# A change to a kernel

A Trainium2 kernel in raw Bass. Each change is traced through the code before it is run; then its result is given, and at the end why.

## The inputs

The reference program's inputs, by name, type and shape:

~~~text
x: float32 [64, 128, 128]
adj: float32 [64, 128, 128]
nodemask: bool [64, 128]
L0_gnn_W: float32 [128, 128]
L0_gnn_b: float32 [128]
L1_gnn_W1: float32 [256, 128]
L1_gnn_b1: float32 [128]
L1_gnn_W2: float32 [128, 128]
L1_gnn_b2: float32 [128]
L1_gnn_gamma: float32 [128]
L1_gnn_beta: float32 [128]
L2_gnn_theta: float32 [128, 128]
L2_gnn_bias: float32 [128]
L3_gnn_W1: float32 [128, 128]
L3_gnn_b1: float32 [128]
L3_gnn_W2: float32 [128, 128]
L3_gnn_b2: float32 [128]
L3_gnn_eps: float32 [1]
~~~

## The kernel

This version passes the check below.

~~~python
from contextlib import ExitStack
import concourse.bass as bass
from concourse import mybir
F32 = mybir.dt.float32
BF16 = mybir.dt.bfloat16
F16 = mybir.dt.float16
U8 = mybir.dt.uint8
ALU = mybir.AluOpType
ACT = mybir.ActivationFunctionType
AX = mybir.AxisListType
P = 128
GRAPHS = 64
EPS = 1e-5
NB = 4
CW = NB * P
SLOTS = 2
ROUNDS = GRAPHS // (NB * SLOTS)
CHUNKS = GRAPHS // NB
UG = 8
GW = UG * P
GROUPS = GRAPHS * P // UG
RING = 4
ITERS = GROUPS // RING
GPG = P // UG
QUAD = 4
QUADS = P // QUAD
PARTS = 3
DVE_UNITS = 1
ACT_UNITS = UG - DVE_UNITS
AHEAD = 3
SZ = 64.0
SW = 64.0
def gnn_stack(nc, x, adj, nodemask, w0, b0, w1, b1, w2, b2, gamma, beta, theta, bias2,
              w31, b31, w32, b32, eps3, out):
    a_scratch = nc.dram_tensor("a_scratch", [GRAPHS, PARTS, P, P], BF16, kind="Internal").ap()
    with ExitStack() as ctx:
        def sb(name, shape, dt=F32):
            return ctx.enter_context(nc.sbuf_tensor(name, shape, dt))
        def sem(name):
            return ctx.enter_context(nc.semaphore(name))
        X = sb("X", [P, GRAPHS * P])
        ADJT = sb("ADJT", [P, GRAPHS * P])
        NAT = sb("NAT", [P, GRAPHS * P])
        BT = sb("BT", [P, GRAPHS * P])
        S = sb("S", [P, GRAPHS])
        DINV = sb("DINV", [P, GRAPHS])
        DSQ = sb("DSQ", [P, GRAPHS])
        MASK = sb("MASK", [P, GRAPHS])
        W0 = sb("W0", [P, P]); W1A = sb("W1A", [P, P]); W1B = sb("W1B", [P, P]); W2 = sb("W2", [P, P])
        W2C = sb("W2C", [P, P])
        NW2C = sb("NW2C", [P, P])
        TH = sb("TH", [P, P]); W31 = sb("W31", [P, P]); W32 = sb("W32", [P, P])
        B0R = sb("B0R", [P, P]); B2R = sb("B2R", [P, P]); BETAR = sb("BETAR", [P, P])
        BIAS2R = sb("BIAS2R", [P, P]); B32R = sb("B32R", [P, P])
        B2C = sb("B2C", [P, P])
        B1 = sb("B1", [P, 1]); NB1 = sb("NB1", [P, 1]); B31 = sb("B31", [P, 1])
        GAM = sb("GAM", [P, 1]); E3 = sb("E3", [P, 1]); E3P1 = sb("E3P1", [P, 1]); EPSC = sb("EPSC", [P, 1])
        MEANS = sb("MEANS", [P, 4])
        IDENT = sb("IDENT", [P, P])
        GAMS = sb("GAMS", [P, 1])
        DIAGE = sb("DIAGE", [P, P])
        NHALF = sb("NHALF", [P, UG])
        MRAW = sb("MRAW", [GRAPHS, P], U8); MROW = sb("MROW", [GRAPHS, P])
        SEL = sb("SEL", [P, QUADS, P], BF16)
        def slots(name, shape, dt=F32):
            return [sb(f"{name}{c}", shape, dt) for c in range(SLOTS)]
        ADJ = slots("ADJ", [P, NB, P])
        H = slots("H", [P, NB, P])
        TT = slots("TT", [P, NB, P])
        T1 = slots("T1", [P, NB, P])
        AF = slots("AF", [P, NB, P])
        APART = slots("APART", [P, NB, PARTS, P], BF16)
        ST = slots("ST", [P, NB, 6]); MV = slots("MV", [P, NB, 2])
        SD = slots("SD", [P, NB]); RS = slots("RS", [P, NB]); NM = slots("NM", [P, NB])
        RSD = slots("RSD", [P, NB]); NMD = slots("NMD", [P, NB])
        HID = sb("HID", [P, RING, UG, P])
        AROWS = sb("AROWS", [P, 2, QUAD * P], BF16)
        ZH = sb("ZH", [P, RING, UG, P], F16)
        ZL = sb("ZL", [P, RING, UG, P], F16)
        JUNK = [t[:].rearrange("p b l -> p (b l)").bitcast(BF16).rearrange("p (u l) -> p u l", l=P) for t in AF]
        STZ = sb("STZ", [P, RING, DVE_UNITS, 6])
        VAR = sb("VAR", [P, RING, UG, 2])
        VE = sb("VE", [P, RING, UG]); RSTD = sb("RSTD", [P, RING, UG]); W32F = sb("W32F", [P, RING, UG])
        W16 = sb("W16", [P, RING, UG, 2], F16)
        PS = ctx.enter_context(nc.psum_tensor("PS", [P, 8, 512], F32))
        def bank(c, k):
            return PS[:, 4 * c + k, :].rearrange("p (b l) -> p b l", b=NB)
        def chunk(t, n):
            return t[:, bass.ds(n * CW, CW)].rearrange("p (b l) -> p b l", b=NB)
        def graph_at(base):
            if isinstance(base, int):
                return base * RING // GPG
            return nc.s_assert_within(base >> 2, 0, GRAPHS - 1,
                                      skip_runtime_bounds_check_because="base is below ITERS")
        def rows4(t):
            return t[:, :].rearrange("p (o l) -> p o l", o=1).broadcast_to([P, NB, P])
        def cols4(t, n):
            return t[:, bass.ds(n * NB, NB)].rearrange("p (b o) -> p b o", o=1).broadcast_to([P, NB, P])
        weights_in = sem("weights_in"); passed = sem("passed")
        const_step = sem("const_step"); pool_const = sem("pool_const"); ident_ready = sem("ident_ready")
        setup_step = sem("setup_step"); setup_done = sem("setup_done")
        mask_turned = sem("mask_turned")
        loaded = [sem(f"loaded{c}") for c in range(SLOTS)]
        reloaded = [sem(f"reloaded{c}") for c in range(SLOTS)]
        a_stored = [sem(f"a_stored{c}") for c in range(SLOTS)]
        out_stored = [sem(f"out_stored{c}") for c in range(SLOTS)]
        class Norm:
            def __init__(self, n):
                self.stats, self.var, self.std, self.rstd, self.scale, self.scaled, self.h = (
                    sem(f"ln{n}_{s}") for s in ("stats", "var", "std", "rstd", "scale", "scaled", "h"))
        ln = [Norm(n) for n in range(4)]
        adj_turned = sem("adj_turned"); adjt_kept = sem("adjt_kept"); rowsum = sem("rowsum")
        l0_agg = sem("l0_agg"); l0_agg_copied = sem("l0_agg_copied"); l0_out = sem("l0_out")
        l0_biased = sem("l0_biased"); x1_ready = sem("x1_ready")
        h_turned = sem("h_turned"); h_turned_copied = sem("h_turned_copied")
        ab_ready = sem("ab_ready"); na_kept = sem("na_kept"); b_kept = sem("b_kept")
        a_prod = sem("a_prod"); a_full = sem("a_full"); a_part0 = sem("a_part0")
        a_rest = sem("a_rest"); a_part1 = sem("a_part1"); a_part2 = sem("a_part2")
        rows_in = sem("rows_in"); hid_ready = sem("hid_ready"); z_ready = sem("z_ready")
        zl_ready = sem("zl_ready")
        act_used = sem("act_used")
        bn_done = sem("bn_done"); var_ready = sem("var_ready")
        weight_step = sem("weight_step"); weight_ready = sem("weight_ready")
        ring_free = sem("ring_free"); u_free = sem("u_free")
        deg_ready = sem("deg_ready"); deg_root = sem("deg_root"); dinv_ready = sem("dinv_ready")
        beta_prod = sem("beta_prod"); beta_added = sem("beta_added"); u_scaled = sem("u_scaled"); u_turned = sem("u_turned")
        x2_ready = sem("x2_ready"); bias_added = sem("bias_added")
        l2_agg = sem("l2_agg"); l2_agg_copied = sem("l2_agg_copied"); l2_out = sem("l2_out")
        l2_normed = sem("l2_normed"); x3_ready = sem("x3_ready")
        l3_agg = sem("l3_agg"); l3_agg_copied = sem("l3_agg_copied"); l3_mid = sem("l3_mid")
        l3_relu = sem("l3_relu"); l3_out = sem("l3_out"); l3_biased = sem("l3_biased")
        l3_masked = sem("l3_masked"); x4_ready = sem("x4_ready")
        WEIGHT_LOADS = 17
        def wait_apart(eng, semaphore, count):
            eng.wait_ge(semaphore, count)
            eng.sem_inc(passed, 1)
        block = ctx.enter_context(nc.Block())
        @block.sync
        def _(sp):
            def column(v):
                return v.rearrange("(p o) -> p o", o=1)
            def everywhere(v):
                return v.rearrange("(o l) -> o l", o=1).broadcast_to([P, P])
            def load(n, c):
                sp.dma_start(chunk(X, n), x[bass.ds(n * NB, NB)].rearrange("b n f -> n b f")).then_inc(loaded[c], 16)
                sp.dma_start(ADJ[c][:], adj[bass.ds(n * NB, NB)].rearrange("b n f -> n b f")).then_inc(loaded[c], 16)
            def store_a(n, c):
                sp.wait_ge(a_part2, n + 1)
                sp.dma_start(a_scratch[bass.ds(n * NB, NB)].rearrange("b t i l -> i (b t) l"),
                             APART[c][:].rearrange("p b t l -> p (b t) l")).then_inc(a_stored[c], 16)
            for c in range(SLOTS):
                load(c, c)
                sp.sem_inc(a_stored[c], 16)
            for dst, src in ((W0, w0), (W1A, w1[0:P]), (W1B, w1[P:2 * P]), (W2, w2), (TH, theta),
                             (W31, w31), (W32, w32), (B0R, everywhere(b0)), (B2R, everywhere(b2)),
                             (BETAR, everywhere(beta)), (BIAS2R, everywhere(bias2)), (B32R, everywhere(b32)),
                             (B1, column(b1)), (B31, column(b31)), (GAM, column(gamma)),
                             (E3, eps3.rearrange("(o l) -> o l", o=1).broadcast_to([P, 1])), (MRAW, nodemask)):
                sp.dma_start(dst[:], src).then_inc(weights_in, 16)
            with sp.Fori(1, ROUNDS) as r:
                for c in range(SLOTS):
                    sp.wait_ge(adj_turned, r * SLOTS + (c + 1 - SLOTS))
                    sp.wait_ge(rowsum, r * SLOTS + (c + 1 - SLOTS))
                    load(r * SLOTS + c, c)
                for c in range(SLOTS):
                    store_a((r - 1) * SLOTS + c, c)
            for c in range(SLOTS):
                store_a((ROUNDS - 1) * SLOTS + c, c)
            for c in range(SLOTS):
                sp.wait_ge(a_stored[c], 16 * (ROUNDS + 1))
            def load_rows(b, slot):
                sp.dma_start(AROWS[0:PARTS * QUADS, slot, :],
                             a_scratch[b].rearrange("t (q s) l -> (t q) (s l)", s=QUAD)).then_inc(rows_in, 16)
            load_rows(0, 0)
            sp.wait_ge(rows_in, 16)
            load_rows(1, 1)
            with sp.Fori(1, GRAPHS // 2) as t:
                for k in range(2):
                    sp.wait_ge(rows_in, t * 32 + 16 * k)
                    sp.wait_ge(z_ready, t * (4 * GPG) + 2 * GPG * (k - 1))
                    load_rows(t * 2 + k, k)
            def reload(n, c):
                sp.dma_start(ADJ[c][:], adj[bass.ds(n * NB, NB)].rearrange("b n f -> n b f")).then_inc(reloaded[c], 16)
            def store_out(n, c):
                sp.wait_ge(x4_ready, n + 1)
                sp.dma_start(out[bass.ds(n * NB, NB)].rearrange("b n f -> n b f"), chunk(X, n)).then_inc(out_stored[c], 16)
            for c in range(SLOTS):
                reload(c, c)
            with sp.Fori(1, ROUNDS) as r:
                for c in range(SLOTS):
                    sp.wait_ge(l3_agg, r * SLOTS + (c + 1 - SLOTS))
                    reload(r * SLOTS + c, c)
                for c in range(SLOTS):
                    store_out((r - 1) * SLOTS + c, c)
            for c in range(SLOTS):
                store_out((ROUNDS - 1) * SLOTS + c, c)
            for c in range(SLOTS):
                sp.wait_ge(out_stored[c], 16 * ROUNDS)
        @block.gpsimd
        def _(pool):
            nc.gpsimd.memset(IDENT[:], 0.0).then_inc(const_step, 1)
            nc.gpsimd.memset(SEL[:], 0.0).then_inc(const_step, 1)
            nc.gpsimd.memset(AROWS[:], 0.0).then_inc(pool_const, 1)
            nc.gpsimd.memset(NHALF[:], -0.5).then_inc(pool_const, 1)
            nc.gpsimd.memset(EPSC[:], EPS).then_inc(pool_const, 1)
            pool.wait_ge(const_step, 2)
            nc.gpsimd.affine_select(out=IDENT[:], in_=IDENT[:], compare_op=ALU.not_equal, fill=1.0, base=0,
                                    pattern=[[-1, P]], channel_multiplier=1).then_inc(ident_ready, 1)
            for t in range(PARTS):
                pool.wait_ge(const_step, 2 + t)
                nc.gpsimd.affine_select(out=SEL[:], in_=SEL[:], compare_op=ALU.not_equal, fill=1.0, base=-QUADS * t,
                                        pattern=[[-1, QUADS], [0, P]], channel_multiplier=1).then_inc(const_step, 1)
            pool.wait_ge(adjt_kept, CHUNKS)
            pool.wait_ge(pool_const, 3)
            with pool.Fori(0, ITERS) as it:
                for s in range(RING):
                    g1 = it * RING + (s + 1)
                    pool.wait_ge(act_used, it * (2 * RING) + 2 * (s + 1))
                    wait_apart(pool, var_ready, g1)
                    nc.gpsimd.tensor_scalar(VE[:, s], VAR[:, s, :, 1], 1.0 / (SZ * SZ * SW * SW), EPS / (SW * SW),
                                            ALU.mult, ALU.add).then_inc(weight_step, 1)
                    pool.wait_ge(weight_step, it * (3 * RING) + (3 * s + 1))
                    nc.gpsimd.tensor_tensor(RSTD[:, s], VE[:, s], NHALF[:], ALU.pow).then_inc(weight_step, 1)
                    pool.wait_ge(weight_step, it * (3 * RING) + (3 * s + 2))
                    turned = ADJT[:, bass.ds(it * (RING * UG) + s * UG, UG)]
                    nc.gpsimd.tensor_tensor(W32F[:, s], RSTD[:, s], turned, ALU.mult)
                    nc.gpsimd.tensor_tensor(W16[:, s, :, 0], RSTD[:, s], turned, ALU.mult).then_inc(weight_step, 1)
                    pool.wait_ge(weight_step, it * (3 * RING) + (3 * s + 3))
                    nc.gpsimd.tensor_tensor(W16[:, s, :, 1], W32F[:, s], W16[:, s, :, 0],
                                            ALU.subtract).then_inc(weight_ready, 1)
            with pool.Fori(0, ROUNDS) as r:
                for c in range(SLOTS):
                    n = r * SLOTS + c
                    if c == 0:
                        pool.wait_ge(rowsum, CHUNKS)
                    nc.gpsimd.tensor_tensor(T1[c][:], rows4(BETAR), cols4(S, n), ALU.mult).then_inc(beta_prod, 1)
                for c in range(SLOTS):
                    n = r * SLOTS + c
                    pool.wait_ge(beta_prod, n + 1)
                    nc.gpsimd.tensor_tensor(chunk(X, n), chunk(X, n), T1[c][:], ALU.add).then_inc(beta_added, 1)
                for c in range(SLOTS):
                    n = r * SLOTS + c
                    wait_apart(pool, ln[2].h, n + 1)
                    nc.gpsimd.tensor_tensor(chunk(X, n), chunk(X, n), rows4(BIAS2R), ALU.add).then_inc(bias_added, 1)
                pool.wait_ge(x4_ready, r * SLOTS + SLOTS)
        @block.scalar
        def _(act):
            def norm_std(L, c, n):
                act.wait_ge(L.var, n + 1)
                nc.scalar.activation(SD[c][:], MV[c][:, :, 1], ACT.Sqrt, bias=EPSC[:, 0:1]).then_inc(L.std, 1)
            def norm_relu(L, c, n, rs, nm, ready):
                wait_apart(act, ready, n + 1)
                for b in range(NB):
                    ins = nc.scalar.activation(H[c][:, b, :], X[:, bass.ds(n * CW + b * P, P)], ACT.Relu,
                                               bias=nm[c][:, b:b + 1], scale=rs[c][:, b:b + 1])
                ins.then_inc(L.h, 1)
            act.wait_ge(pool_const, 3)
            act.wait_ge(setup_done, 1)
            with act.Fori(0, ROUNDS) as r:
                for c in range(SLOTS):
                    n = r * SLOTS + c
                    act.wait_ge(adj_turned, n + 1)
                    nc.scalar.activation(chunk(ADJT, n), bank(c, 0), ACT.Copy).then_inc(adjt_kept, 1)
                for c in range(SLOTS):
                    norm_std(ln[0], c, r * SLOTS + c)
                for c in range(SLOTS):
                    norm_relu(ln[0], c, r * SLOTS + c, RS, NM, ln[0].scale)
                for c in range(SLOTS):
                    n = r * SLOTS + c
                    act.wait_ge(l0_agg, n + 1)
                    nc.scalar.activation(TT[c][:], bank(c, 1), ACT.Copy).then_inc(l0_agg_copied, 1)
                for c in range(SLOTS):
                    norm_std(ln[1], c, r * SLOTS + c)
                for c in range(SLOTS):
                    norm_relu(ln[1], c, r * SLOTS + c, RS, NM, ln[1].scale)
                for c in range(SLOTS):
                    n = r * SLOTS + c
                    act.wait_ge(h_turned, n + 1)
                    nc.scalar.activation(TT[c][:], bank(c, 3), ACT.Copy).then_inc(h_turned_copied, 1)
                for c in range(SLOTS):
                    n = r * SLOTS + c
                    act.wait_ge(ab_ready, n + 1)
                    nc.scalar.activation(H[c][:], bank(c, 0), ACT.Identity, bias=NB1[:, 0:1], scale=-1.0)
                    nc.scalar.activation(chunk(NAT, n), bank(c, 0), ACT.Identity, bias=NB1[:, 0:1],
                                         scale=-1.0).then_inc(na_kept, 1)
                for c in range(SLOTS):
                    n = r * SLOTS + c
                    act.wait_ge(a_full, n + 1)
                    act.wait_ge(a_stored[c], r * 16 + 16)
                    nc.scalar.activation(APART[c][:, :, 0, :], AF[c][:], ACT.Copy).then_inc(a_part0, 1)
                for c in range(SLOTS):
                    n = r * SLOTS + c
                    act.wait_ge(a_rest, n + 1)
                    nc.scalar.activation(APART[c][:, :, 1, :], T1[c][:], ACT.Copy).then_inc(a_part1, 1)
            with act.Fori(0, ITERS) as it:
                for s in range(RING):
                    zb = 2 * (s % 2)
                    act.wait_ge(z_ready, it * (2 * RING) + 2 * (s + 1))
                    act.wait_ge(ring_free, it * RING + (s + 1))
                    nc.scalar.activation(ZH[:, s].rearrange("p u l -> p (u l)"),
                                         PS[:, zb:zb + 2, :].rearrange("p a l -> p (a l)"), ACT.Copy)
                    for u in range(ACT_UNITS):
                        ins = nc.scalar.activation(JUNK[s % 2][:, u, :], PS[:, zb + u // QUAD, (u % QUAD) * P:(u % QUAD + 1) * P],
                                                   ACT.Square, scale=float(P) ** -0.5,
                                                   accum_out=VAR[:, s, u, 1:2])
                        if u in (QUAD - 1, ACT_UNITS - 1):
                            ins.then_inc(act_used, 1)
            act.wait_ge(deg_ready, 1)
            nc.scalar.activation(DSQ[:], DINV[:], ACT.Sqrt).then_inc(deg_root, 1)
            act.wait_ge(u_free, GROUPS // 2 + 2)
            with act.Fori(0, ROUNDS) as r:
                for c in range(SLOTS):
                    n = r * SLOTS + c
                    nc.scalar.activation(AF[c][:], chunk(NAT, n), ACT.Copy, scale=GAMS[:, 0:1]).then_inc(u_scaled, 1)
                for c in range(SLOTS):
                    norm_std(ln[2], c, r * SLOTS + c)
                for c in range(SLOTS):
                    norm_relu(ln[2], c, r * SLOTS + c, RSD, NMD, ln[2].scaled)
                for c in range(SLOTS):
                    n = r * SLOTS + c
                    act.wait_ge(l2_agg, n + 1)
                    nc.scalar.activation(TT[c][:], bank(c, 1), ACT.Copy).then_inc(l2_agg_copied, 1)
                for c in range(SLOTS):
                    norm_std(ln[3], c, r * SLOTS + c)
                for c in range(SLOTS):
                    norm_relu(ln[3], c, r * SLOTS + c, RS, NM, ln[3].scale)
                for c in range(SLOTS):
                    n = r * SLOTS + c
                    act.wait_ge(l3_agg, n + 1)
                    nc.scalar.activation(TT[c][:], bank(c, 3), ACT.Copy).then_inc(l3_agg_copied, 1)
                for c in range(SLOTS):
                    n = r * SLOTS + c
                    act.wait_ge(l3_mid, n + 1)
                    nc.scalar.activation(AF[c][:], bank(c, 0), ACT.Relu, bias=B31[:, 0:1]).then_inc(l3_relu, 1)
                act.wait_ge(l3_out, r * SLOTS + SLOTS)
        @block.vector
        def _(dve):
            def norm_stats(L, c, n):
                for b in range(NB):
                    ins = nc.vector.bn_stats(ST[c][:, b, :], X[:, bass.ds(n * CW + b * P, P)])
                ins.then_inc(L.stats, 1)
            def norm_var(L, c, n):
                wait_apart(dve, L.stats, n + 1)
                for b in range(NB):
                    ins = nc.vector.bn_aggr(MV[c][:, b, :], ST[c][:, b, :])
                ins.then_inc(L.var, 1)
            def norm_rstd(L, c, n):
                dve.wait_ge(L.std, n + 1)
                nc.vector.reciprocal(RS[c][:], SD[c][:]).then_inc(L.rstd, 1)
            def norm_shift(L, c, n):
                dve.wait_ge(L.rstd, n + 1)
                nc.vector.scalar_tensor_tensor(out=NM[c][:], in0=MV[c][:, :, 0], scalar=-1.0, in1=RS[c][:],
                                               op0=ALU.mult, op1=ALU.mult).then_inc(L.scale, 1)
            dve.wait_ge(weights_in, 16 * WEIGHT_LOADS)
            nc.vector.tensor_reduce(MEANS[:, 0:1], W2[:], AX.X, ALU.add)
            nc.vector.tensor_reduce(MEANS[:, 1:2], B2R[:], AX.X, ALU.add)
            nc.vector.tensor_scalar(NB1[:], B1[:], -1.0, None, ALU.mult)
            nc.vector.tensor_copy(MROW[:], MRAW[:])
            nc.vector.tensor_scalar(E3P1[:], E3[:], 1.0, None, ALU.add).then_inc(setup_step, 1)
            dve.wait_ge(setup_step, 1)
            nc.vector.tensor_scalar(MEANS[:, 2:4], MEANS[:, 0:2], 1.0 / P, None, ALU.mult).then_inc(setup_step, 1)
            dve.wait_ge(setup_step, 2)
            dve.wait_ge(ident_ready, 1)
            nc.vector.tensor_scalar(W2C[:], W2[:], MEANS[:, 2:3], SZ, ALU.subtract, ALU.mult)
            nc.vector.tensor_scalar(NW2C[:], W2[:], MEANS[:, 2:3], -SZ, ALU.subtract, ALU.mult)
            nc.vector.tensor_scalar(B2C[:], B2R[:], MEANS[:, 3:4], SZ, ALU.subtract, ALU.mult)
            nc.vector.tensor_scalar(GAMS[:], GAM[:], 1.0 / (SZ * SW), None, ALU.mult)
            nc.vector.tensor_scalar(DIAGE[:], IDENT[:], E3P1[:, 0:1], None, ALU.mult).then_inc(setup_done, 1)
            with dve.Fori(0, ROUNDS) as r:
                for c in range(SLOTS):
                    dve.wait_ge(loaded[c], r * 32 + 32)
                    norm_stats(ln[0], c, r * SLOTS + c)
                for c in range(SLOTS):
                    norm_var(ln[0], c, r * SLOTS + c)
                for c in range(SLOTS):
                    n = r * SLOTS + c
                    nc.vector.tensor_reduce(S[:, bass.ds(n * NB, NB)], ADJ[c][:], AX.X, ALU.add).then_inc(rowsum, 1)
                for c in range(SLOTS):
                    norm_rstd(ln[0], c, r * SLOTS + c)
                for c in range(SLOTS):
                    norm_shift(ln[0], c, r * SLOTS + c)
                for c in range(SLOTS):
                    n = r * SLOTS + c
                    dve.wait_ge(l0_out, n + 1)
                    nc.vector.tensor_tensor(T1[c][:], bank(c, 2), rows4(B0R), ALU.add).then_inc(l0_biased, 1)
                for c in range(SLOTS):
                    n = r * SLOTS + c
                    dve.wait_ge(l0_biased, n + 1)
                    nc.vector.scalar_tensor_tensor(out=chunk(X, n), in0=T1[c][:], scalar=0.0, in1=chunk(X, n),
                                                   op0=ALU.max, op1=ALU.add).then_inc(x1_ready, 1)
                for c in range(SLOTS):
                    wait_apart(dve, x1_ready, r * SLOTS + (c + 1))
                    norm_stats(ln[1], c, r * SLOTS + c)
                for c in range(SLOTS):
                    norm_var(ln[1], c, r * SLOTS + c)
                for c in range(SLOTS):
                    norm_rstd(ln[1], c, r * SLOTS + c)
                for c in range(SLOTS):
                    norm_shift(ln[1], c, r * SLOTS + c)
                for c in range(SLOTS):
                    n = r * SLOTS + c
                    dve.wait_ge(ab_ready, n + 1)
                    nc.vector.tensor_copy(chunk(BT, n), bank(c, 1)).then_inc(b_kept, 1)
                for c in range(SLOTS):
                    n = r * SLOTS + c
                    dve.wait_ge(a_prod, n + 1)
                    nc.vector.tensor_tensor(AF[c][:], bank(c, 2), rows4(B2C), ALU.add).then_inc(a_full, 1)
                for c in range(SLOTS):
                    n = r * SLOTS + c
                    dve.wait_ge(a_part0, n + 1)
                    nc.vector.tensor_tensor(T1[c][:], AF[c][:], APART[c][:, :, 0, :], ALU.subtract).then_inc(a_rest, 1)
                for c in range(SLOTS):
                    n = r * SLOTS + c
                    dve.wait_ge(a_part1, n + 1)
                    nc.vector.tensor_tensor(APART[c][:, :, 2, :], T1[c][:], APART[c][:, :, 1, :],
                                            ALU.subtract).then_inc(a_part2, 1)
            def hidden(base, k, q):
                a = NAT[:, bass.ds(base * (RING * UG) + (k * UG + q * QUAD), QUAD)]
                b = BT[:, bass.ds(graph_at(base) * P, P)]
                nc.vector.tensor_tensor(HID[:, k, q * QUAD:(q + 1) * QUAD],
                                        a.rearrange("p (u o) -> p u o", o=1).broadcast_to([P, QUAD, P]),
                                        b.rearrange("p (o j) -> p o j", o=1).broadcast_to([P, QUAD, P]),
                                        ALU.max).then_inc(hid_ready, 1)
            def keep_u(it, pair):
                dve.wait_ge(ring_free, it * RING + (2 * pair + 2 + RING))
                nc.vector.tensor_reduce(NAT[:, bass.ds(it * (RING * UG) + pair * 2 * UG, 2 * UG)],
                                        PS[:, 6 + pair, 0:4 * UG].rearrange("p (i t) -> p i t", t=2),
                                        AX.X, ALU.add).then_inc(u_free, 1)
            def group(it, s, ahead, keep):
                def low_part(q):
                    dve.wait_ge(act_used, it * (2 * RING) + (2 * s + 1 + q))
                    units = slice(QUAD * q, QUAD * (q + 1))
                    nc.vector.tensor_tensor(ZL[:, s, units].rearrange("p u l -> p (u l)"), PS[:, zb + q, :],
                                            ZH[:, s, units].rearrange("p u l -> p (u l)"),
                                            ALU.subtract).then_inc(zl_ready, 1)
                zb = 2 * (s % 2)
                low_part(0)
                if ahead:
                    hidden(it + (s + AHEAD) // RING, (s + AHEAD) % RING, 0)
                low_part(1)
                for u in range(DVE_UNITS):
                    col = (ACT_UNITS + u) % QUAD * P
                    ins = nc.vector.bn_stats(STZ[:, s, u, :], PS[:, zb + 1, col:col + P])
                ins.then_inc(bn_done, 1)
                if ahead:
                    hidden(it + (s + AHEAD) // RING, (s + AHEAD) % RING, 1)
                if keep and s % 2 == 0:
                    keep_u(it - 1, s // 2)
                wait_apart(dve, bn_done, it * RING + (s + 1))
                for u in range(DVE_UNITS):
                    ins = nc.vector.bn_aggr(VAR[:, s, ACT_UNITS + u, :], STZ[:, s, u, :])
                ins.then_inc(var_ready, 1)
            dve.sem_inc(u_free, 2)
            dve.wait_ge(na_kept, CHUNKS)
            dve.wait_ge(b_kept, CHUNKS)
            for k in range(AHEAD):
                for q in range(2):
                    hidden(0, k, q)
            for s in range(RING):
                group(0, s, True, False)
            with dve.Fori(1, ITERS - 1) as it:
                for s in range(RING):
                    group(it, s, True, True)
            for s in range(RING):
                group(ITERS - 1, s, s + AHEAD < RING, True)
            for pair in range(2):
                keep_u(ITERS - 1, pair)
            dve.wait_ge(rowsum, CHUNKS)
            nc.vector.tensor_scalar(DINV[:], S[:], 1.0, None, ALU.add).then_inc(deg_ready, 1)
            dve.wait_ge(deg_root, 1)
            nc.vector.reciprocal(DINV[:], DSQ[:]).then_inc(dinv_ready, 1)
            dve.wait_ge(mask_turned, 1)
            nc.vector.tensor_copy(MASK[:], PS[:, 7, 0:GRAPHS]).then_inc(setup_step, 1)
            with dve.Fori(0, ROUNDS) as r:
                for c in range(SLOTS):
                    n = r * SLOTS + c
                    dve.wait_ge(u_turned, n + 1)
                    dve.wait_ge(beta_added, n + 1)
                    nc.vector.tensor_tensor(chunk(X, n), chunk(X, n), bank(c, 0), ALU.add).then_inc(x2_ready, 1)
                for c in range(SLOTS):
                    wait_apart(dve, x2_ready, r * SLOTS + (c + 1))
                    norm_stats(ln[2], c, r * SLOTS + c)
                for c in range(SLOTS):
                    norm_var(ln[2], c, r * SLOTS + c)
                for c in range(SLOTS):
                    norm_rstd(ln[2], c, r * SLOTS + c)
                for c in range(SLOTS):
                    norm_shift(ln[2], c, r * SLOTS + c)
                for c in range(SLOTS):
                    n = r * SLOTS + c
                    dve.wait_ge(ln[2].scale, n + 1)
                    dve.wait_ge(dinv_ready, 1)
                    nc.vector.tensor_tensor(RSD[c][:], RS[c][:], DINV[:, bass.ds(n * NB, NB)], ALU.mult)
                    nc.vector.tensor_tensor(NMD[c][:], NM[c][:], DINV[:, bass.ds(n * NB, NB)],
                                            ALU.mult).then_inc(ln[2].scaled, 1)
                for c in range(SLOTS):
                    n = r * SLOTS + c
                    dve.wait_ge(l2_out, n + 1)
                    nc.vector.tensor_tensor(T1[c][:], bank(c, 2), cols4(DINV, n), ALU.mult).then_inc(l2_normed, 1)
                for c in range(SLOTS):
                    n = r * SLOTS + c
                    dve.wait_ge(l2_normed, n + 1)
                    dve.wait_ge(bias_added, n + 1)
                    nc.vector.tensor_tensor(chunk(X, n), T1[c][:], chunk(X, n), ALU.add).then_inc(x3_ready, 1)
                for c in range(SLOTS):
                    wait_apart(dve, x3_ready, r * SLOTS + (c + 1))
                    norm_stats(ln[3], c, r * SLOTS + c)
                for c in range(SLOTS):
                    norm_var(ln[3], c, r * SLOTS + c)
                for c in range(SLOTS):
                    norm_rstd(ln[3], c, r * SLOTS + c)
                for c in range(SLOTS):
                    norm_shift(ln[3], c, r * SLOTS + c)
                for c in range(SLOTS):
                    n = r * SLOTS + c
                    dve.wait_ge(l3_out, n + 1)
                    nc.vector.tensor_tensor(T1[c][:], bank(c, 1), rows4(B32R), ALU.add).then_inc(l3_biased, 1)
                for c in range(SLOTS):
                    n = r * SLOTS + c
                    dve.wait_ge(l3_biased, n + 1)
                    dve.wait_ge(setup_step, 3)
                    nc.vector.tensor_tensor(T1[c][:], T1[c][:], cols4(MASK, n), ALU.mult).then_inc(l3_masked, 1)
                for c in range(SLOTS):
                    n = r * SLOTS + c
                    dve.wait_ge(l3_masked, n + 1)
                    nc.vector.tensor_tensor(chunk(X, n), T1[c][:], chunk(X, n), ALU.add).then_inc(x4_ready, 1)
        @block.tensor
        def _(pe):
            def four(dst, c, lhs, rhs, *more):
                pairs = [(lhs, rhs), *more]
                for b in range(NB):
                    for k, (l, m) in enumerate(pairs):
                        ins = nc.tensor.matmul(dst[:, b, :], l(b), m(b), start=(k == 0), stop=(k == len(pairs) - 1))
                return ins
            def graph_of(t, n):
                return lambda b: t[:, bass.ds(n * CW + b * P, P)]
            pe.wait_ge(ident_ready, 1)
            pe.wait_ge(setup_done, 1)
            with pe.Fori(0, ROUNDS) as r:
                for c in range(SLOTS):
                    n = r * SLOTS + c
                    pe.wait_ge(loaded[c], r * 32 + 32)
                    for b in range(NB):
                        ins = nc.tensor.transpose(bank(c, 0)[:, b, :], ADJ[c][:, b, :], IDENT[:])
                    ins.then_inc(adj_turned, 1)
                for c in range(SLOTS):
                    n = r * SLOTS + c
                    pe.wait_ge(adjt_kept, n + 1)
                    pe.wait_ge(ln[0].h, n + 1)
                    four(bank(c, 1), c, lambda b: H[c][:, b, :], graph_of(ADJT, n)).then_inc(l0_agg, 1)
                for c in range(SLOTS):
                    n = r * SLOTS + c
                    pe.wait_ge(l0_agg_copied, n + 1)
                    four(bank(c, 2), c, lambda b: TT[c][:, b, :], lambda b: W0[:]).then_inc(l0_out, 1)
                for c in range(SLOTS):
                    n = r * SLOTS + c
                    pe.wait_ge(ln[1].h, n + 1)
                    for b in range(NB):
                        ins = nc.tensor.transpose(bank(c, 3)[:, b, :], H[c][:, b, :], IDENT[:])
                    ins.then_inc(h_turned, 1)
                for c in range(SLOTS):
                    n = r * SLOTS + c
                    pe.wait_ge(h_turned_copied, n + 1)
                    ht = TT[c][:].rearrange("p b l -> p (b l)")
                    nc.tensor.matmul(PS[:, 4 * c, :], W1A[:], ht, start=True, stop=True)
                    nc.tensor.matmul(PS[:, 4 * c + 1, :], W1B[:], ht, start=True, stop=True).then_inc(ab_ready, 1)
                for c in range(SLOTS):
                    n = r * SLOTS + c
                    pe.wait_ge(na_kept, n + 1)
                    for b in range(NB):
                        ins = nc.tensor.matmul(bank(c, 2)[:, b, :], H[c][:, b, :], NW2C[:], start=True, stop=True)
                    ins.then_inc(a_prod, 1)
                pe.wait_ge(b_kept, r * SLOTS + SLOTS)
                pe.wait_ge(a_full, r * SLOTS + SLOTS)
            def product(base, k, first=False):
                graph = graph_at(base)
                if k == 0:
                    pe.wait_ge(rows_in, graph * 16 + 16)
                for q in range(2):
                    pe.wait_ge(hid_ready, base * (2 * RING) + (2 * k + q + 1))
                    if not first and q == 0:
                        pe.wait_ge(zl_ready, base * (2 * RING) + (2 * k - 3))
                    if not first and q == 1:
                        pe.wait_ge(bn_done, base * RING + (k - 1))
                    zq = PS[:, 2 * (k % 2) + q, :]
                    nc.tensor.matmul(zq, SEL[:, bass.ds((base & 3) * (2 * RING) + (2 * k + q), 1), :].rearrange("p o j -> p (o j)"),
                                     AROWS[:, bass.ds(graph & 1, 1), :].rearrange("p o l -> p (o l)"),
                                     start=True, stop=False, skip_group_check=True)
                    for u in range(QUAD):
                        ins = nc.tensor.matmul(zq[:, u * P:(u + 1) * P], HID[:, k, QUAD * q + u, :], W2C[:],
                                               start=False, stop=(u == QUAD - 1), skip_group_check=True)
                    ins.then_inc(z_ready, 1)
            def weighted_sum(base, k):
                pe.wait_ge(weight_ready, base * RING + (k + 1))
                pe.wait_ge(zl_ready, base * (2 * RING) + (2 * k + 2))
                if k % 2 == 0:
                    pe.wait_ge(u_free, base * 2 + (k // 2 + 1))
                for u in range(UG):
                    col = 2 * ((k % 2) * UG + u)
                    nc.tensor.matmul(PS[:, 6 + k // 2, col:col + 2], ZH[:, k, u, :], W16[:, k, u, :],
                                     start=True, stop=False, skip_group_check=True)
                    ins = nc.tensor.matmul(PS[:, 6 + k // 2, col:col + 1], ZL[:, k, u, :], W16[:, k, u, 0:1],
                                           start=False, stop=True, skip_group_check=True)
                ins.then_inc(ring_free, 1)
            pe.wait_ge(pool_const, 3)
            pe.wait_ge(const_step, 2 + PARTS)
            pe.sem_inc(ring_free, RING)
            product(0, 0, first=True)
            product(0, 1, first=True)
            product(0, 2)
            with pe.Fori(0, ITERS - 1) as it:
                for s in range(RING):
                    product(it + (s + 3) // RING, (s + 3) % RING)
                    weighted_sum(it, s)
            product(ITERS - 1, RING - 1)
            for s in range(RING):
                weighted_sum(ITERS - 1, s)
            pe.wait_ge(bn_done, GROUPS)
            pe.wait_ge(u_free, GROUPS // 2 + 2)
            nc.tensor.transpose(PS[:, 7, 0:GRAPHS], MROW[:], IDENT[0:GRAPHS, 0:GRAPHS]).then_inc(mask_turned, 1)
            pe.wait_ge(setup_step, 3)
            with pe.Fori(0, ROUNDS) as r:
                for c in range(SLOTS):
                    n = r * SLOTS + c
                    pe.wait_ge(u_scaled, n + 1)
                    for b in range(NB):
                        ins = nc.tensor.transpose(bank(c, 0)[:, b, :], AF[c][:, b, :], IDENT[:])
                    ins.then_inc(u_turned, 1)
                for c in range(SLOTS):
                    n = r * SLOTS + c
                    pe.wait_ge(ln[2].h, n + 1)
                    four(bank(c, 1), c, lambda b: H[c][:, b, :], graph_of(ADJT, n),
                         (lambda b: H[c][:, b, :], lambda b: IDENT[:])).then_inc(l2_agg, 1)
                for c in range(SLOTS):
                    n = r * SLOTS + c
                    pe.wait_ge(l2_agg_copied, n + 1)
                    four(bank(c, 2), c, lambda b: TT[c][:, b, :], lambda b: TH[:]).then_inc(l2_out, 1)
                for c in range(SLOTS):
                    n = r * SLOTS + c
                    pe.wait_ge(ln[3].h, n + 1)
                    pe.wait_ge(reloaded[c], r * 16 + 16)
                    four(bank(c, 3), c, lambda b: H[c][:, b, :], lambda b: ADJ[c][:, b, :],
                         (lambda b: H[c][:, b, :], lambda b: DIAGE[:])).then_inc(l3_agg, 1)
                for c in range(SLOTS):
                    n = r * SLOTS + c
                    pe.wait_ge(l3_agg_copied, n + 1)
                    nc.tensor.matmul(PS[:, 4 * c, :], W31[:], TT[c][:].rearrange("p b l -> p (b l)"),
                                     start=True, stop=True).then_inc(l3_mid, 1)
                for c in range(SLOTS):
                    n = r * SLOTS + c
                    pe.wait_ge(l3_relu, n + 1)
                    four(bank(c, 1), c, lambda b: AF[c][:, b, :], lambda b: W32[:]).then_inc(l3_out, 1)
                pe.wait_ge(l3_biased, r * SLOTS + SLOTS)
_ARGS = ["x", "adj", "nodemask", "L0_gnn_W", "L0_gnn_b", "L1_gnn_W1", "L1_gnn_b1", "L1_gnn_W2", "L1_gnn_b2",
         "L1_gnn_gamma", "L1_gnn_beta", "L2_gnn_theta", "L2_gnn_bias", "L3_gnn_W1", "L3_gnn_b1", "L3_gnn_W2",
         "L3_gnn_b2", "L3_gnn_eps"]
def kernel(**inputs):
    import numpy as _np
    import concourse.bacc as _bacc
    from concourse import mybir as _mybir
    from concourse.bass_utils import run_bass_kernel_spmd as _run
    nc = _bacc.Bacc("TRN2", target_bir_lowering=False, num_devices=1)
    arrays, args = {}, []
    for name in _ARGS:
        a = _np.ascontiguousarray(inputs[name])
        if a.dtype == _np.bool_:
            a = a.view(_np.uint8)
        arrays[f"in_{name}"] = a
        args.append(nc.dram_tensor(f"in_{name}", a.shape, _mybir.dt.from_np(a.dtype), kind="ExternalInput").ap())
    out = nc.dram_tensor("out_x", (GRAPHS, P, P), F32, kind="ExternalOutput").ap()
    gnn_stack(nc, *args, out)
    r = _run(nc, [arrays], core_ids=[0])
    return r.results[0]["out_x"]
~~~

## The check

Each version is built for the chip and then run in the instruction-level simulator with its race detector on. The run must end, and the outputs must be finite and agree with the reference within bounds. A version can fail by a data race, a semaphore race, a deadlock, NaN or inf, wrong values, a read of memory that it has not written, or a refusal by the build. The simulator fills memory that was never written with NaN and refuses most reads of bytes that still belong to an earlier tile. The race detector takes semaphore waits and drains, with what follows from them, as order. Queue order serves between TensorE's matmuls and transposes, except in the row-tile case below; on another engine it does not order a compute instruction's write after an earlier compute instruction's read, whatever the distance. It also counts as data races, when nothing orders them, two engines on one PSUM bank and 32-partition quadrant, reads included; two matmuls from different row tiles of one tiling mode into one bank and quadrant; and two Pool instructions in which different Q7 cores both read or both write the same 16 partitions, the cores being counted from each operand's start partition. A wait on an engine's compute instruction covers its earlier compute instructions. Most reads of SBUF or PSUM bytes last written under another tensor's name are refused, padding included.

## Change 1, to the kernel above

~~~diff
--- before.py
+++ after.py
@@ -13,7 +13,7 @@
 EPS = 1e-5
 NB = 4
 CW = NB * P
-SLOTS = 2
+SLOTS = 4
 ROUNDS = GRAPHS // (NB * SLOTS)
 CHUNKS = GRAPHS // NB
 UG = 8
@@ -62,29 +62,33 @@
         NHALF = sb("NHALF", [P, UG])
         MRAW = sb("MRAW", [GRAPHS, P], U8); MROW = sb("MROW", [GRAPHS, P])
         SEL = sb("SEL", [P, QUADS, P], BF16)
-        def slots(name, shape, dt=F32):
-            return [sb(f"{name}{c}", shape, dt) for c in range(SLOTS)]
-        ADJ = slots("ADJ", [P, NB, P])
-        H = slots("H", [P, NB, P])
-        TT = slots("TT", [P, NB, P])
-        T1 = slots("T1", [P, NB, P])
-        AF = slots("AF", [P, NB, P])
-        APART = slots("APART", [P, NB, PARTS, P], BF16)
+        RINGS = 4 * SLOTS * CW
+        ARENA = sb("ARENA", [P, RINGS + SLOTS * CW + SLOTS * CW * PARTS // 2])
+        def share(first, words, dt=F32):
+            t = ARENA[:, first:first + words]
+            return t if dt == F32 else t.bitcast(dt)
+        H, TT, T1, AF = ([share((k * SLOTS + c) * CW, CW).rearrange("p (b l) -> p b l", b=NB) for c in range(SLOTS)]
+                         for k in range(4))
+        ADJ = [share(RINGS + c * CW, CW).rearrange("p (b l) -> p b l", b=NB) for c in range(SLOTS)]
+        APART = [share(RINGS + SLOTS * CW + c * CW * PARTS // 2, CW * PARTS // 2, BF16)
+                 .rearrange("p (b t l) -> p b t l", b=NB, t=PARTS) for c in range(SLOTS)]
+        def slots(name, shape):
+            return [sb(f"{name}{c}", shape) for c in range(SLOTS)]
         ST = slots("ST", [P, NB, 6]); MV = slots("MV", [P, NB, 2])
         SD = slots("SD", [P, NB]); RS = slots("RS", [P, NB]); NM = slots("NM", [P, NB])
         RSD = slots("RSD", [P, NB]); NMD = slots("NMD", [P, NB])
-        HID = sb("HID", [P, RING, UG, P])
+        HID = share(0, RING * GW).rearrange("p (r u j) -> p r u j", r=RING, u=UG)
+        ZH = share(RING * GW, RING * GW // 2, F16).rearrange("p (r u l) -> p r u l", r=RING, u=UG)
+        ZL = share(RING * GW * 3 // 2, RING * GW // 2, F16).rearrange("p (r u l) -> p r u l", r=RING, u=UG)
+        JUNK = share(RINGS + SLOTS * CW, ACT_UNITS * P, BF16).rearrange("p (r u l) -> p r u l", r=2, u=ACT_UNITS)
         AROWS = sb("AROWS", [P, 2, QUAD * P], BF16)
-        ZH = sb("ZH", [P, RING, UG, P], F16)
-        ZL = sb("ZL", [P, RING, UG, P], F16)
-        JUNK = [t[:].rearrange("p b l -> p (b l)").bitcast(BF16).rearrange("p (u l) -> p u l", l=P) for t in AF]
         STZ = sb("STZ", [P, RING, DVE_UNITS, 6])
         VAR = sb("VAR", [P, RING, UG, 2])
         VE = sb("VE", [P, RING, UG]); RSTD = sb("RSTD", [P, RING, UG]); W32F = sb("W32F", [P, RING, UG])
         W16 = sb("W16", [P, RING, UG, 2], F16)
         PS = ctx.enter_context(nc.psum_tensor("PS", [P, 8, 512], F32))
         def bank(c, k):
-            return PS[:, 4 * c + k, :].rearrange("p (b l) -> p b l", b=NB)
+            return PS[:, 2 * c + k, :].rearrange("p (b l) -> p b l", b=NB)
         def chunk(t, n):
             return t[:, bass.ds(n * CW, CW)].rearrange("p (b l) -> p b l", b=NB)
         def graph_at(base):
@@ -210,6 +214,16 @@
                 pool.wait_ge(const_step, 2 + t)
                 nc.gpsimd.affine_select(out=SEL[:], in_=SEL[:], compare_op=ALU.not_equal, fill=1.0, base=-QUADS * t,
                                         pattern=[[-1, QUADS], [0, P]], channel_multiplier=1).then_inc(const_step, 1)
+            with pool.Fori(0, ROUNDS) as r:
+                for c in range(SLOTS):
+                    n = r * SLOTS + c
+                    pool.wait_ge(a_part0, n + 1)
+                    nc.gpsimd.tensor_tensor(AF[c][:], AF[c][:], APART[c][:, :, 0, :], ALU.subtract).then_inc(a_rest, 1)
+                for c in range(SLOTS):
+                    n = r * SLOTS + c
+                    pool.wait_ge(a_part1, n + 1)
+                    nc.gpsimd.tensor_tensor(APART[c][:, :, 2, :], AF[c][:], APART[c][:, :, 1, :],
+                                            ALU.subtract).then_inc(a_part2, 1)
             pool.wait_ge(adjt_kept, CHUNKS)
             pool.wait_ge(pool_const, 3)
             with pool.Fori(0, ITERS) as it:
@@ -228,6 +242,7 @@
                     pool.wait_ge(weight_step, it * (3 * RING) + (3 * s + 3))
                     nc.gpsimd.tensor_tensor(W16[:, s, :, 1], W32F[:, s], W16[:, s, :, 0],
                                             ALU.subtract).then_inc(weight_ready, 1)
+            pool.wait_ge(u_free, GROUPS // 2 + 2)
             with pool.Fori(0, ROUNDS) as r:
                 for c in range(SLOTS):
                     n = r * SLOTS + c
@@ -276,22 +291,24 @@
                 for c in range(SLOTS):
                     n = r * SLOTS + c
                     act.wait_ge(h_turned, n + 1)
-                    nc.scalar.activation(TT[c][:], bank(c, 3), ACT.Copy).then_inc(h_turned_copied, 1)
+                    nc.scalar.activation(TT[c][:], bank(c, 1), ACT.Copy).then_inc(h_turned_copied, 1)
                 for c in range(SLOTS):
                     n = r * SLOTS + c
                     act.wait_ge(ab_ready, n + 1)
+                    act.wait_ge(a_stored[c], r * 16 + 16)
                     nc.scalar.activation(H[c][:], bank(c, 0), ACT.Identity, bias=NB1[:, 0:1], scale=-1.0)
                     nc.scalar.activation(chunk(NAT, n), bank(c, 0), ACT.Identity, bias=NB1[:, 0:1],
                                          scale=-1.0).then_inc(na_kept, 1)
                 for c in range(SLOTS):
                     n = r * SLOTS + c
                     act.wait_ge(a_full, n + 1)
-                    act.wait_ge(a_stored[c], r * 16 + 16)
                     nc.scalar.activation(APART[c][:, :, 0, :], AF[c][:], ACT.Copy).then_inc(a_part0, 1)
                 for c in range(SLOTS):
                     n = r * SLOTS + c
                     act.wait_ge(a_rest, n + 1)
-                    nc.scalar.activation(APART[c][:, :, 1, :], T1[c][:], ACT.Copy).then_inc(a_part1, 1)
+                    nc.scalar.activation(APART[c][:, :, 1, :], AF[c][:], ACT.Copy).then_inc(a_part1, 1)
+            for c in range(SLOTS):
+                act.wait_ge(a_stored[c], 16 * (ROUNDS + 1))
             with act.Fori(0, ITERS) as it:
                 for s in range(RING):
                     zb = 2 * (s % 2)
@@ -300,7 +317,7 @@
                     nc.scalar.activation(ZH[:, s].rearrange("p u l -> p (u l)"),
                                          PS[:, zb:zb + 2, :].rearrange("p a l -> p (a l)"), ACT.Copy)
                     for u in range(ACT_UNITS):
-                        ins = nc.scalar.activation(JUNK[s % 2][:, u, :], PS[:, zb + u // QUAD, (u % QUAD) * P:(u % QUAD + 1) * P],
+                        ins = nc.scalar.activation(JUNK[:, s % 2, u, :], PS[:, zb + u // QUAD, (u % QUAD) * P:(u % QUAD + 1) * P],
                                                    ACT.Square, scale=float(P) ** -0.5,
                                                    accum_out=VAR[:, s, u, 1:2])
                         if u in (QUAD - 1, ACT_UNITS - 1):
@@ -327,7 +344,7 @@
                 for c in range(SLOTS):
                     n = r * SLOTS + c
                     act.wait_ge(l3_agg, n + 1)
-                    nc.scalar.activation(TT[c][:], bank(c, 3), ACT.Copy).then_inc(l3_agg_copied, 1)
+                    nc.scalar.activation(TT[c][:], bank(c, 1), ACT.Copy).then_inc(l3_agg_copied, 1)
                 for c in range(SLOTS):
                     n = r * SLOTS + c
                     act.wait_ge(l3_mid, n + 1)
@@ -382,7 +399,7 @@
                 for c in range(SLOTS):
                     n = r * SLOTS + c
                     dve.wait_ge(l0_out, n + 1)
-                    nc.vector.tensor_tensor(T1[c][:], bank(c, 2), rows4(B0R), ALU.add).then_inc(l0_biased, 1)
+                    nc.vector.tensor_tensor(T1[c][:], bank(c, 0), rows4(B0R), ALU.add).then_inc(l0_biased, 1)
                 for c in range(SLOTS):
                     n = r * SLOTS + c
                     dve.wait_ge(l0_biased, n + 1)
@@ -404,16 +421,7 @@
                 for c in range(SLOTS):
                     n = r * SLOTS + c
                     dve.wait_ge(a_prod, n + 1)
-                    nc.vector.tensor_tensor(AF[c][:], bank(c, 2), rows4(B2C), ALU.add).then_inc(a_full, 1)
-                for c in range(SLOTS):
-                    n = r * SLOTS + c
-                    dve.wait_ge(a_part0, n + 1)
-                    nc.vector.tensor_tensor(T1[c][:], AF[c][:], APART[c][:, :, 0, :], ALU.subtract).then_inc(a_rest, 1)
-                for c in range(SLOTS):
-                    n = r * SLOTS + c
-                    dve.wait_ge(a_part1, n + 1)
-                    nc.vector.tensor_tensor(APART[c][:, :, 2, :], T1[c][:], APART[c][:, :, 1, :],
-                                            ALU.subtract).then_inc(a_part2, 1)
+                    nc.vector.tensor_tensor(AF[c][:], bank(c, 0), rows4(B2C), ALU.add).then_inc(a_full, 1)
             def hidden(base, k, q):
                 a = NAT[:, bass.ds(base * (RING * UG) + (k * UG + q * QUAD), QUAD)]
                 b = BT[:, bass.ds(graph_at(base) * P, P)]
@@ -453,6 +461,8 @@
             dve.sem_inc(u_free, 2)
             dve.wait_ge(na_kept, CHUNKS)
             dve.wait_ge(b_kept, CHUNKS)
+            dve.wait_ge(a_prod, CHUNKS)
+            dve.wait_ge(a_part2, CHUNKS)
             for k in range(AHEAD):
                 for q in range(2):
                     hidden(0, k, q)
@@ -496,7 +506,7 @@
                 for c in range(SLOTS):
                     n = r * SLOTS + c
                     dve.wait_ge(l2_out, n + 1)
-                    nc.vector.tensor_tensor(T1[c][:], bank(c, 2), cols4(DINV, n), ALU.mult).then_inc(l2_normed, 1)
+                    nc.vector.tensor_tensor(T1[c][:], bank(c, 0), cols4(DINV, n), ALU.mult).then_inc(l2_normed, 1)
                 for c in range(SLOTS):
                     n = r * SLOTS + c
                     dve.wait_ge(l2_normed, n + 1)
@@ -551,24 +561,24 @@
                 for c in range(SLOTS):
                     n = r * SLOTS + c
                     pe.wait_ge(l0_agg_copied, n + 1)
-                    four(bank(c, 2), c, lambda b: TT[c][:, b, :], lambda b: W0[:]).then_inc(l0_out, 1)
+                    four(bank(c, 0), c, lambda b: TT[c][:, b, :], lambda b: W0[:]).then_inc(l0_out, 1)
                 for c in range(SLOTS):
                     n = r * SLOTS + c
                     pe.wait_ge(ln[1].h, n + 1)
                     for b in range(NB):
-                        ins = nc.tensor.transpose(bank(c, 3)[:, b, :], H[c][:, b, :], IDENT[:])
+                        ins = nc.tensor.transpose(bank(c, 1)[:, b, :], H[c][:, b, :], IDENT[:])
                     ins.then_inc(h_turned, 1)
                 for c in range(SLOTS):
                     n = r * SLOTS + c
                     pe.wait_ge(h_turned_copied, n + 1)
                     ht = TT[c][:].rearrange("p b l -> p (b l)")
-                    nc.tensor.matmul(PS[:, 4 * c, :], W1A[:], ht, start=True, stop=True)
-                    nc.tensor.matmul(PS[:, 4 * c + 1, :], W1B[:], ht, start=True, stop=True).then_inc(ab_ready, 1)
+                    nc.tensor.matmul(PS[:, 2 * c, :], W1A[:], ht, start=True, stop=True)
+                    nc.tensor.matmul(PS[:, 2 * c + 1, :], W1B[:], ht, start=True, stop=True).then_inc(ab_ready, 1)
                 for c in range(SLOTS):
                     n = r * SLOTS + c
                     pe.wait_ge(na_kept, n + 1)
                     for b in range(NB):
-                        ins = nc.tensor.matmul(bank(c, 2)[:, b, :], H[c][:, b, :], NW2C[:], start=True, stop=True)
+                        ins = nc.tensor.matmul(bank(c, 0)[:, b, :], H[c][:, b, :], NW2C[:], start=True, stop=True)
                     ins.then_inc(a_prod, 1)
                 pe.wait_ge(b_kept, r * SLOTS + SLOTS)
                 pe.wait_ge(a_full, r * SLOTS + SLOTS)
@@ -634,17 +644,17 @@
                 for c in range(SLOTS):
                     n = r * SLOTS + c
                     pe.wait_ge(l2_agg_copied, n + 1)
-                    four(bank(c, 2), c, lambda b: TT[c][:, b, :], lambda b: TH[:]).then_inc(l2_out, 1)
+                    four(bank(c, 0), c, lambda b: TT[c][:, b, :], lambda b: TH[:]).then_inc(l2_out, 1)
                 for c in range(SLOTS):
                     n = r * SLOTS + c
                     pe.wait_ge(ln[3].h, n + 1)
                     pe.wait_ge(reloaded[c], r * 16 + 16)
-                    four(bank(c, 3), c, lambda b: H[c][:, b, :], lambda b: ADJ[c][:, b, :],
+                    four(bank(c, 1), c, lambda b: H[c][:, b, :], lambda b: ADJ[c][:, b, :],
                          (lambda b: H[c][:, b, :], lambda b: DIAGE[:])).then_inc(l3_agg, 1)
                 for c in range(SLOTS):
                     n = r * SLOTS + c
                     pe.wait_ge(l3_agg_copied, n + 1)
-                    nc.tensor.matmul(PS[:, 4 * c, :], W31[:], TT[c][:].rearrange("p b l -> p (b l)"),
+                    nc.tensor.matmul(PS[:, 2 * c, :], W31[:], TT[c][:].rearrange("p b l -> p (b l)"),
                                      start=True, stop=True).then_inc(l3_mid, 1)
                 for c in range(SLOTS):
                     n = r * SLOTS + c
~~~

### Trace

1. The hunks in order.
 - `SLOTS` goes 2 to 4, so `ROUNDS` is 4 and `CHUNKS` stays 16.
 - One tensor `ARENA` replaces the slot tensors, `HID`, `ZH`, `ZL` and `JUNK`. `bank(c, k)` becomes bank 2c+k.
 - Pool gains a phase-one loop (`a_rest`, `a_part2`) and a wait on `u_free`.
 - Scalar: bank indices change, the `a_stored` wait moves ahead of the `H` copy, `a_part1` reads `AF`, a final `a_stored` wait is added, `JUNK` is reindexed.
 - Vector: banks renumbered, the two subtractions removed, waits on `a_prod` and `a_part2` added before `hidden`; bank 2 becomes bank 0 at `l2_out`.
 - Tensor: banks 2 and 3 become 0 and 1; `4 * c` becomes `2 * c`.

2. Arena layout in words, per partition.
 - `RINGS` = 4·4·512 = 8192. H is 0–2047, TT 2048–4095, T1 4096–6143, AF 6144–8191, ADJ 8192–10239, APART 10240–13311.
 - HID takes 4096 words, which is H and TT. ZH is 4096–6143, exactly T1. ZL starts at 4096·3/2 = 6144, exactly AF.
 - JUNK is 896 words from 10240: 1792 bf16 = 2·7·128. It covers APART[0] (768 words) and 128 words of APART[1]. ADJ is touched by no ring.
 - All bytes carry the name `ARENA`, so no read crosses a tensor name.

3. Space. The old slot and ring tensors took 20480 + 6144 + 16384 + 8192 + 8192 = 59392 bytes; `ARENA` takes 53248. Small per-slot statistics grow by 416 bytes. The total shrinks. PSUM indices run 0 to 7.

4. Operand legality. Pool's new `tensor_tensor` operands are SBUF (AF in fp32, APART in bf16), all from partition 0, so each Q7 core works on its own 16 partitions. Pool touches no PSUM, as the Trainium skill's PSUM page requires. The bitcasts start on whole words, so alignment holds. `APART[c][:, :, 0, :]` is a stepped pattern within one partition.

5. Phase-one PSUM, slot c = 3 (banks 6 and 7).
 - The transpose fills 6; Scalar copies it (`adjt_kept`). PE waits for that before `l0_agg` into 7.
 - `l0_out` now goes into 6: is Scalar's read of 6 finished? `pe.wait_ge(adjt_kept, n + 1)` came earlier.
 - `h_turned` goes into 7 after `l0_agg_copied`.
 - The W1A matmul into 6 needs Vector's `l0_biased` read finished. PE has waited on `ln[1].h`, which follows `ln[1].scale`, and that Vector work follows `x1_ready`, which waits on `l0_biased`. Bank 7 is guarded by `h_turned_copied`.
 - `a_prod` now goes into 6, where Scalar has just read twice; `na_kept` sits on the second read and PE waits for it.
 - The next round's writes follow `b_kept` and `a_full` at r*4+4. No two engines meet on a bank here.

6. Phase-one AF, APART and T1.
 - Vector writes AF (`a_full`). Scalar reads it (`a_part0`), Pool rewrites it in place after `a_part0`, Scalar reads the remainder after `a_rest`, and Pool subtracts part 1 after `a_part1`. That is the same split as before, so values hold.
 - Does Vector's next-round write of AF[c] follow Pool's last read? At r = 1, Scalar waits `a_stored[c]` ≥ 32 before the H copy. The store waited on `a_part2` ≥ c+1. Then `na_kept`, `a_prod` and Vector's wait on `a_prod` complete the chain. The moved wait closes it, and Scalar's own AF reads precede `na_kept`.
 - The part-0 write of APART still follows that wait, and Pool's part-2 write follows through `a_part0` and `a_part1`.
 - T1 now has only Vector accesses in this phase. Its read is covered by the later wait on `x1_ready`.

7. Could the moved wait deadlock? At r = 1 Scalar needs the round-0 stores. SP in its trip r = 1 first loads, waiting on `adj_turned` and `rowsum` of round 0 (1 to 4), then stores round 0 after `a_part2`. Those depend on Scalar's round 0 only. At r = 3 the target is 64, reached by 16 + 3·16. Pool takes all four `a_part0` waits before any `a_part1` wait, and Scalar issues in that same order. Nothing cycles.

8. H and TT between rounds. Scalar rewrites H at `norm_relu` of the next round after waiting on `adj_turned`, which PE issues after `a_prod`. The TT copies follow `l0_agg` and `h_turned`, each later on PE than the previous TT read. H's rewrite at `ab_ready` follows PE's transposes. These close.

9. Entry to phase two.
 - HID over H and TT: Vector waits `na_kept`, `b_kept` and `a_prod`, each 16. `na_kept` covers Scalar's writes; `a_prod` covers PE's reads of H and, earlier, TT.
 - ZL over AF: `dve.wait_ge(a_part2, CHUNKS)` covers Pool's reads, and Scalar's through `a_part1`.
 - ZH over T1: Scalar writes after `z_ready`, hence after PE, `hid_ready` and Vector's last T1 read.
 - JUNK over APART: Scalar waits every `a_stored[c]` ≥ 80 = 16 + 4·16, so the DMA reads have landed. SP's last stores need only `a_part2`, so this wait resolves.
 - PE's first two `product` calls write banks 0–3 after the last `b_kept` and `a_full` waits; banks 6 and 7 are covered by the same waits.

10. Inside phase two the rings keep their shapes and semaphores. JUNK alternates on s % 2 with u up to 6, in bounds. Every square still writes a separate junk unit within a group, and reuse two groups later has the `z_ready` wait between: that product waited on `zl_ready`, whose Vector work waited on `act_used`. SP's `reload` of ADJ may overlap this phase, but no ring touches ADJ. The last row-sum read precedes `a_full`, which reaches SP through `a_part2`; the last adjacency transposes precede `a_prod`, in the same chain.
 AROWS: Pool's memset precedes its `a_part2` instructions, so SP's row loads stay ordered.

11. Leaving phase two. Last `keep_u`: it = 255, pair = 1 waits `ring_free` ≥ 1020 + 8 = 1028 = 4 + 1024. `u_free` ends at 2 + 512 = 514 = `GROUPS // 2 + 2`.
 - Scalar's AF write over ZL, and H and TT over HID, follow its `u_free` wait.
 - Pool's T1 write over ZH would be unordered against PE's reads without `pool.wait_ge(u_free, GROUPS // 2 + 2)`, which is present. It also covers Vector's reads of ZH.
 - Vector's increments do not depend on Pool's third phase.

12. Phase-three PSUM.
 - The mask transpose uses bank 7, now bank(3, 1); PE waits `setup_step` ≥ 3 before the loop.
 - `l2_out` into 2c follows Vector's `x2_ready` read via `ln[2].h`. `l3_agg` into 2c+1 follows `l2_agg_copied`. `l3_mid` into 2c follows Vector's `l2_normed` read via `ln[3].h`. `l3_out` into 2c+1 follows `l3_agg_copied`.
 - The next round's transpose into 2c follows `l3_relu`; 2c+1 follows `l3_biased`.
 - T1 on Pool in the next round follows `x4_ready`, r*4+4. AF on Scalar follows `l3_out`. `out_stored` ends at 64 = 16·`ROUNDS`.

13. Weighing. No fault was met. The riskiest new access is Vector's `a_full` write to AF[c] against Pool's `a_part2` read one round earlier, closed by the moved `act.wait_ge(a_stored[c], r * 16 + 16)`. Next is Pool's T1 write over ZH, closed by the added `u_free` wait. What remains open is only how the builder treats bitcast slices of one wide tensor, which the printed lines do not show to be a problem. The forecast is a pass.

Verdict before the run: it passes the check (chance of passing: 88 in 100).

### Result

The version passed the check.

## Why change 1 passed

A near version failed with a data race:

~~~text
RaceCondition: Single-core race (core 0)
WRITE(ARENA) without proper synchronization with prior op READ(ARENA) which is PE instruction #26913, but this WRITE is only synchronized with PE instructions through #26912.
Prior Instruction I-2737 :  PE Matmult wait:S[u_free]>=511 out=[dt.float32@PS_set+3072:[[4096, 128], [1, 2]]] in=[dt.float16@W16_set:[[64, 128], [1, 2]], dt.float16@ARENA_set+8192:[[26624, 128], [1, 128]]] start_tensor_calc=True stop_tensor_calc=False tile_size=(128, 128) tile_position=(0, 0) 
[cut]
~~~

From that version to this one:

~~~diff
--- before.py
+++ after.py
@@ -243,4 +243,5 @@
                     nc.gpsimd.tensor_tensor(W16[:, s, :, 1], W32F[:, s], W16[:, s, :, 0],
                                             ALU.subtract).then_inc(weight_ready, 1)
+            pool.wait_ge(u_free, GROUPS // 2 + 2)
             with pool.Fori(0, ROUNDS) as r:
                 for c in range(SLOTS):
~~~

The easiest place to break is Pool's first write of phase three. The arena puts `ZH` at `RING * GW` = word 4096, which is where T1 starts (2·4·512 = 4096). In the kernel before the change, `T1` and `ZH` were separate tensors, so Pool could start `T1[c][:]` early.

After its ring loop Pool knows only the work behind `var_ready` and `act_used`. The last of these follows PE's `product(ITERS - 1, RING - 1)`. PE's `weighted_sum(ITERS - 1, s)` comes after that and still reads `ZH`.

The added `pool.wait_ge(u_free, GROUPS // 2 + 2)` closes this. 514 = 2 + 512, and the last `keep_u` waits for `ring_free` ≥ 1028 = 4 + 1024, the end of the last weighted sum.

The near version lacks only that line. Its message shows a PE read at `ARENA_set+8192` in fp16 elements, word 4096, with `u_free` ≥ 511 = 255·2 + 1 and output at `PS_set+3072`, bank 6. That is the first matmul of `weighted_sum(255, 0)`. The unsynchronized write is likely Pool's product into `T1[0]`; the message does not name the writer.

The deciding rule, from the check and the message, is that a write needs a semaphore path from an earlier read on another engine.

On a chip. No chip run of this version is shown, and a pass in the simulator leaves that open.

The trace in hindsight. The forecast was right. Step 11 decided it: it named Pool's T1 write over `ZH` against PE's reads and the `u_free` wait that orders it, which is what the near version's run shows. Its numbers recount: 1020 + 8 = 1028 and 2 + 512 = 514. The layout in step 2 and the totals in step 3 (59392 and 53248 bytes) also recount.

Step 10 is incomplete: the `zl_ready` wait at q = 0 covers only the first half's `act_used`; the second half is covered by `bn_done`, through `low_part(1)`.

Step 13 ranked the AF write above the T1 write; no run tests the AF chain without its wait. Its open doubt about bitcast slices is settled for the build and the simulator.

To carry over. When separate tensors are folded onto shared bytes, check for each engine's first write in the next phase that a wait reaches the last reader of the old view, including a reader on an engine that the writer previously needed no wait for.
